# A change to a kernel

A Trainium2 kernel in raw Bass. Each change is traced through the code before it is run; then its result is given, and at the end why.

## The inputs

From the reference program:

~~~python
kernel_name = 'mk_gnn_preln_d2_gnn_r8_b52c8a'
~~~

The reference program's inputs, by name, type and shape:

~~~text
x: float32 [6250, 128]
src: int32 [106250]
dst: int32 [106250]
edge_attr_128: float32 [106250, 128]
edge_weight: float32 [106250]
L0_gnn_W_msg: float32 [384, 128]
L0_gnn_W_self: float32 [128, 128]
L1_gnn_W1_l: float32 [128, 128]
L1_gnn_b1_l: float32 [128]
L1_gnn_W1_r: float32 [128, 128]
L1_gnn_W2_l: float32 [128, 128]
L1_gnn_b2_l: float32 [128]
L1_gnn_W2_r: float32 [128, 128]
~~~

## The kernel

This version passes the check below. Parts that the changes do not touch are left out, as marked.

~~~python
from contextlib import ExitStack
import numpy as np
import concourse.bass as bass
from concourse import mybir
# ... lines 5 to 11 stand in the diff
E = 106250
D = 128
NB = 49
NP = NB * 128
NT = 831
EP = NT * 128
NV = 277
PADN = 6252
FAR = 30000
NWC = 13
# ... lines 22 to 27 stand in the diff
def node_span(e0, e1):
    lo = 0
    while lo < N and 17 * (lo + 1) + spread(lo + 1) <= e0:
        lo += 1
    hi = lo
    while hi < NP and 17 * hi - spread(hi) <= e1:
        hi += 1
    return lo, hi
def cover_blocks():
    out = []
    for g in range(NG):
        lo, hi = node_span(1536 * g, min(1536 * g + 1535, EP - 1))
        hi = min(hi, PADN + 1)
        out.append((lo // 128, min((hi + 127) // 128, NB)))
    out[-1] = (out[-1][0], NB)
    return out
def cand_start(w):
    return int(min(max((68 * w - 1030) // 128, 0), NT - NCAND))
CI, CIO, CI32, CP, CP32, CDUM, CTHR, CT0, CLB, CUB, CC1, CC2 = np.cumsum(
    [0, 128, 128, 32, 1, 1, 1, NWC, NWC, 1, 1, NWC]).tolist()
NCON = CC2 + NWC
KA, KB, KF, KL, KG, KH, KC = np.cumsum([0, 832, 831, 3, 3, 1, 1]).tolist()
NIDX = 2 * NT + NV + NG
NCHK = KC + NWC * NCAND
def constants():
# ... lines 53 to 56 left out
    c[:, CI32:CI32 + 32] = np.arange(32)
    c[:, CP] = p
    c[:, CP32] = p % 32
    c[:, CDUM] = NP + p
    cov = cover_blocks()
    c[:, CLB] = 0
    c[:, CUB] = NP
    for g, (a, b) in enumerate(cov):
        c[g, CLB] = 128 * a
        c[g, CUB] = 128 * b - 1
    for k in range(NWC):
        w = 128 * k + p
        t0 = np.array([cand_start(v) for v in w])
        c[:, CTHR + k] = 4 * w
# ... lines 71 to 74 left out
def layout(x, src, dst, ea, ew, wm, ws, w1l, b1, w1r, w2l, b2, w2r):
# ... lines 76 to 81 left out
    def fold(a):
        return np.ascontiguousarray(a.reshape(NV, 128, 3).transpose(1, 0, 2).reshape(128, NT))
    p = np.arange(128)
    chk = np.zeros((128, NCHK), np.int32)
    chk[:, KA:KA + 832] = dstf[(NT * p)[:, None] + np.arange(832)[None]]
    chk[:, KB:KB + 831] = dstf[(NT * p)[:, None] + 128 + np.arange(831)[None]]
    v = np.minimum(3 * p[:, None] + np.arange(3)[None], NV - 1)
    chk[:, KF:KF + 3] = dstp[384 * v]
    chk[:, KL:KL + 3] = dstp[384 * v + 383]
    g = np.minimum(p, NG - 1)
    chk[:, KG] = dstp[1536 * g]
    chk[:, KH] = dstp[np.minimum(1536 * g + 1535, EP - 1)]
    for k in range(NWC):
# ... lines 95 to 97 left out
    idx = np.zeros((128, NIDX), np.int32)
    idx[:, 0:NT] = fold(srcp)
    idx[:, NT:2 * NT] = fold(dstp)
    idx[:, 2 * NT:2 * NT + NV] = b3[None]
    b3p = np.concatenate([b3, b3[-1:].repeat(4 * NG - NV)])
    idx[:, 2 * NT + NV:2 * NT + NV + NG] = b3p.reshape(NG, 4).T[p // 32]
    return {
        "x": np.concatenate([x, np.zeros((NP - N, D), np.float32)]),
        "ea": np.concatenate([ea, np.zeros((pad, D), np.float32)]),
        "idx": idx,
        "ew": fold(ewp),
        "chk": chk,
        "con": constants(),
        "dsr": dstp.reshape(NT, 128),
        "rec": np.ascontiguousarray(np.stack([srcf, dstf], 1).reshape(-1, 1)),
        "eww": ewp.reshape(EP, 1),
        "wts": np.concatenate([ws, wm[0:D], wm[D:2 * D], wm[2 * D:], w1l.T, w1r.T, w2l.T, w2r.T], 1),
        "bia": np.ascontiguousarray(np.broadcast_to(np.concatenate([b1, b2])[None], (128, 2 * D))),
    }
def build(nc, A, out):
    ctx = ExitStack()
    def sb(name, shape, dt, where=ctx):
        return where.enter_context(nc.sbuf_tensor(name, shape, dt))
    def sem(name):
        return ctx.enter_context(nc.semaphore(name))
    def dram(name, shape, dt):
# ... lines 124 to 129 stand in the diff
    s2_d = dram("s2_d", (NP + 128, 128), F32)
    g1_d = dram("g1_d", (NP, D), F32)
    g2_d = dram("g2_d", (NP, D), F32)
    with ctx:
        ps = [ctx.enter_context(nc.psum_tensor(f"ps{i}", [128, 512], F32)) for i in range(8)]
        H = sb("H", [128, NB, D], F32)
        con = sb("con", [128, NCON], F32)
        idx = sb("idx", [128, NIDX], I32)
        ew = sb("ew", [128, NT], F32)
        W = sb("W", [128, 8, D], F32)
        bia = sb("bia", [128, 2, D], F32)
        flag = sb("flag", [1, 4], I32)
        ones = sb("ones", [128, 128], F32)
        st = sb("st", [128, 2, 7, 6], F32)
        mv = sb("mv", [128, 2, 7, 2], F32)
        ve = sb("ve", [128, 2, 7], F32)
        sd = sb("sd", [128, 2, 7], F32)
        rs = sb("rs", [128, 2, 7], F32)
        nm = sb("nm", [128, 2, 7], F32)
# ... lines 149 to 170 stand in the diff
        sdf = sb("sdf", [128, 1], F32, slo)
        sR = sb("sR", [128, 258], F32, slo)
        sdg = sb("sdg", [128, 128], F32, slo)
        sel = sb("sel", [128, 128], F32, slo)
        stp = sb("stp", [128, 128], F32, slo)
        sfm = sb("sfm", [128, 4], F32, slo)
        sid = sb("sid", [128, 1], I32, slo)
        sO = sb("sO", [128, 258], F32, slo)
        sT = sb("sT", [128, 384], F32, slo)
        sh = sb("sh", [128, 128], F32, slo)
        sx = sb("sx", [128, 128], F32, slo)
        sy = sb("sy", [128, 128], F32, slo)
        sst = sb("sst", [128, 6], F32, slo)
        smv = sb("smv", [128, 2], F32, slo)
        sv = sb("sv", [128, 8], F32, slo)
        slo.close()
# ... lines 187 to 193 stand in the diff
        s_wf = sem("s_wf")
        s_v = sem("s_v")
        s_vp = sem("s_vp")
        s_flag = sem("s_flag")
        s_ve = sem("s_ve")
        s_sq = sem("s_sq")
        s_rs = sem("s_rs")
        s_ln = sem("s_ln")
        s_hst = sem("s_hst")
        s_dc = sem("s_dc")
        s_pd = {g: sem(f"s_pd{g}") for g in (2, 4, 6)}
        s_go = {k: sem("s_go_" + k) for k in ("sp", "act", "dve", "pe", "pool")}
        chain = [0]
        def link(e, ins):
            chain[0] += 1
            ins.then_inc(s_dc, 1)
            e.wait_ge(s_dc, chain[0])
        def blocks(t):
            return t.rearrange("(b p) f -> p b f", p=128)
        hb = blocks(h_d)
        xb = blocks(A["x"])
        rec2 = A["rec"].rearrange("(e two) o -> e (two o)", two=2)
        def common_sp(e):
# ... lines 217 to 223 stand in the diff
            e.dma_start(bia[:, :, :], A["bia"].rearrange("p (k f) -> p k f", f=D)).then_inc(s_lw, 16)
            for c in range(7):
                e.wait_ge(s_ln, c + 1)
                e.dma_start(hb[:, 7 * c:7 * c + 7, :], H[:, 7 * c:7 * c + 7, :]).then_inc(s_hst, 16)
        def common_dve(e):
            e.memset(ones[:, :], 1.0).then_inc(s_dc, 1)
            chain[0] += 1
            e.wait_ge(s_ld, 32)
            thr = con[:, CTHR:CTHR + NWC]
            cand = chk[:, KC:KC + NWC * NCAND].rearrange("p (k c) -> p k c", c=NCAND)
            link(e, e.tensor_tensor(cnd[:, :, :], cand, thr.unsqueeze(2).broadcast_to([128, NWC, NCAND]), ALU.is_lt))
            link(e, e.tensor_reduce(cnt[:, :], cnd[:, :, :], AX.X, ALU.add))
            link(e, e.scalar_tensor_tensor(c1f[:, :], cnt[:, :], -1.0, con[:, CT0:CT0 + NWC], ALU.add, ALU.add))
            link(e, e.tensor_scalar(c1f[:, :], c1f[:, :], 0.0, None, ALU.max))
            e.tensor_copy(c1i[:, :], c1f[:, :]).then_inc(s_c1, 1)
            e.tensor_tensor(wv[:, 0:13], cnt[:, :], con[:, CC1:CC1 + NWC], ALU.is_lt)
            e.tensor_tensor(wv[:, 13:26], cnt[:, :], con[:, CC2:CC2 + NWC], ALU.is_gt)
            e.scalar_tensor_tensor(wv[:, 26:29], chk[:, KL:KL + 3], -31.0, chk[:, KF:KF + 3], ALU.add, ALU.is_gt)
            e.tensor_tensor(wv[:, 29:30], chk[:, KG:KG + 1], con[:, CLB:CLB + 1], ALU.is_lt)
            e.tensor_tensor(wv[:, 30:31], chk[:, KH:KH + 1], con[:, CUB:CUB + 1], ALU.is_gt)
            link(e, e.tensor_tensor(ck1[:, 0:831], chk[:, KA:KA + 831], chk[:, KA + 1:KA + 832], ALU.is_gt))
            e.tensor_reduce(wv[:, 31:32], ck1[:, 0:831], AX.X, ALU.add)
            e.tensor_scalar(ck2[:, 0:831], chk[:, KA:KA + 831], 2, None, ALU.arith_shift_right)
            link(e, e.tensor_scalar(ck3[:, 0:831], chk[:, KB:KB + 831], 2, None, ALU.arith_shift_right))
            link(e, e.tensor_tensor(ck1[:, 0:831], ck2[:, 0:831], ck3[:, 0:831], ALU.is_equal))
            link(e, e.tensor_reduce(wv[:, 32:33], ck1[:, 0:831], AX.X, ALU.add))
# ... lines 250 to 256 stand in the diff
                for b in range(7):
                    last = e.bn_aggr(mv[:, i, b, :], st[:, i, b, :])
                link(e, last)
                e.tensor_scalar(ve[:, i, :], mv[:, i, :, 1], EPS, None, ALU.add).then_inc(s_ve, 1)
            def scale(c):
                i = c % 2
                e.wait_ge(s_sq, c + 1)
                link(e, e.reciprocal(rs[:, i, :], sd[:, i, :]))
                link(e, e.tensor_tensor(tm[:, i, :], rs[:, i, :], rs[:, i, :], ALU.mult))
                link(e, e.tensor_tensor(tm[:, i, :], tm[:, i, :], ve[:, i, :], ALU.mult))
                link(e, e.tensor_scalar(tm[:, i, :], tm[:, i, :], -0.5, 1.5, ALU.mult, ALU.add))
                if c >= 2:
                    e.wait_ge(s_ln, c - 1)
                link(e, e.tensor_tensor(rs[:, i, :], rs[:, i, :], tm[:, i, :], ALU.mult))
                e.scalar_tensor_tensor(nm[:, i, :], mv[:, i, :, 0], -1.0, rs[:, i, :], ALU.mult, ALU.mult)\
                    .then_inc(s_rs, 1)
            stats(0)
            for c in range(7):
                if c + 1 < 7:
                    stats(c + 1)
                if c == 1:
                    e.wait_ge(s_vp, 1)
                    e.tensor_copy(flag[0:1, 0:1], ps[7][0:1, 0:1]).then_inc(s_flag, 1)
                scale(c)
                if c == 3:
                    e.wait_ge(s_rf, 16 * NWC)
                    link(e, e.tensor_tensor(rcm[:, :, :], rows[:, :, :],
                                            thr.unsqueeze(2).broadcast_to([128, NWC, 128]), ALU.is_lt))
                    link(e, e.tensor_reduce(cnt[:, :], rcm[:, :, :], AX.X, ALU.add))
                    link(e, e.scalar_tensor_tensor(c1f[:, :], c1f[:, :], 128.0, cnt[:, :], ALU.mult, ALU.add))
                    e.tensor_scalar(pos[:, :], c1f[:, :], 2.0, None, ALU.mult).then_inc(s_pos, 1)
        def common_act(e):
            def root(c):
                e.wait_ge(s_ve, c + 1)
                e.activation(sd[:, c % 2, :], ve[:, c % 2, :], ACT.Sqrt).then_inc(s_sq, 1)
            def apply(c):
                e.wait_ge(s_rs, c + 1)
                for b in range(7):
                    last = e.activation(H[:, 7 * c + b, :], H[:, 7 * c + b, :], ACT.Relu,
                                        bias=nm[:, c % 2, b:b + 1], scale=rs[:, c % 2, b:b + 1])
                last.then_inc(s_ln, 1)
# ... lines 298 to 302 left out
        def common_pe(e):
            e.wait_ge(s_v, 1)
            e.matmul(ps[7][0:1, 0:1], vt[:, 0:1], ones[:, 0:1], start=True, stop=True).then_inc(s_vp, 1)
        def common_pool(e):
# ... lines 307 to 311 left out
            for k in range(NWC):
                e.indirect_dma_start(win[:, k, :], None, A["rec"], bass.IndirectOffsetOnAxis(pos[:, k:k + 1], 0))\
                    .then_inc(s_wf, 16)
        def choose(e, general, direct):
            e.wait_ge(s_flag, 1)
            bad = e.value_load(flag[0:1, 0:1], min_val=0, max_val=1 << 24)
            with e.If(bad > 0):
                general(e)
            with e.Else():
                direct(e)
        def turns():
# ... lines 323 to 365 left out
            def mm(o, n, lhs, rhs, start, stop):
                return ("pe", lambda e, b: e.matmul(ps[3][:, o:o + n], lhs, rhs, start=start, stop=stop,
                                                    skip_group_check=True))
# ... lines 369 to 408 left out
            last = sage(s2_d, g2_d, 6) + [
# ... lines 410 to 432 left out
        def general(me):
            def run(e):
                if me in ("sp", "pool"):
                    e.wait_ge(s_hst, 16 * 7)
                if me == "pool":
                    e.wait_ge(s_wf, 16 * NWC)
                if me == "pe":
                    e.wait_ge(s_lw, 32)
                if me == "dve":
                    e.wait_ge(s_wf, 16 * NWC)
                    e.wait_ge(s_ln, 7)
                    e.wait_ge(s_lw, 32)
                groups = turns()
                def body(g, n, steps, i):
                    for s, (who, f) in enumerate(steps):
                        if who == me:
                            if g + s:
                                e.wait_ge(s_go[me], 16)
                                e.sem_clear(s_go[me])
                            ins = f(e, i)
                            if who == "pool":
                                ins.then_inc(s_pd[g], 16)
                                own = sum(w == "pool" for w, _ in steps)
                                nth = sum(w == "pool" for w, _ in steps[:s + 1])
                                e.wait_ge(s_pd[g], i * (16 * own) + 16 * nth)
                                e.sem_inc(s_go[steps[(s + 1) % len(steps)][0]], 16)
                            elif s + 1 < len(steps):
                                ins.then_inc(s_go[steps[s + 1][0]], 16)
                            elif n == 1:
                                ins.then_inc(s_go[groups[g + 1][1][0][0] if g + 1 < len(groups) else "sp"], 16)
                            else:
                                ins.then_inc(s_go[steps[0][0]], 16)
                for g, (n, steps) in enumerate(groups):
                    if any(who == me for who, _ in steps):
                        if n == 1:
                            body(g, n, steps, 0)
                        else:
                            with e.Fori(0, n) as i:
                                body(g, n, steps, i)
                    if n > 1 and steps[0][0] == me and groups[g + 1][1][0][0] != me:
                        e.wait_ge(s_go[me], 16)
                        e.sem_clear(s_go[me])
                        e.sem_inc(s_go[groups[g + 1][1][0][0]], 16)
# ... lines 476 to 505 stand in the diff
    import concourse.bacc as bacc
    from concourse.bass_utils import run_bass_kernel_spmd
    arrays = {"in_" + k: np.ascontiguousarray(v) for k, v in layout(*[np.asarray(inputs[k]) for k in NAMES]).items()}
    nc = bacc.Bacc("TRN2", target_bir_lowering=False, num_devices=1)
    A = {k[3:]: nc.dram_tensor(k, v.shape, mybir.dt.from_np(v.dtype), kind="ExternalInput").ap()
         for k, v in arrays.items()}
    out = nc.dram_tensor("out", (N, D), F32, kind="ExternalOutput").ap()
    build(nc, A, out)
    r = run_bass_kernel_spmd(nc, [arrays], core_ids=[0])
    return r.results[0]["out"]
~~~

## The check

Each version is built for the chip and then run in the instruction-level simulator with its race detector on. The run must end, and the outputs must be finite and agree with the reference within bounds. A version can fail by a data race, a semaphore race, a deadlock, NaN or inf, wrong values, a read of memory that it has not written, or a refusal by the build. The simulator fills memory that was never written with NaN and refuses most reads of bytes that still belong to an earlier tile. The race detector takes semaphore waits and drains, with what follows from them, as order. Queue order serves between TensorE's matmuls and transposes, except in the row-tile case below; on another engine it does not order a compute instruction's write after an earlier compute instruction's read, whatever the distance. It also counts as data races, when nothing orders them, two engines on one PSUM bank and 32-partition quadrant, reads included; two matmuls from different row tiles of one tiling mode into one bank and quadrant; and two Pool instructions in which different Q7 cores both read or both write the same 16 partitions, the cores being counted from each operand's start partition. A wait on an engine's compute instruction covers its earlier compute instructions. Most reads of SBUF or PSUM bytes last written under another tensor's name are refused, padding included.

## Change 1, to the kernel above

~~~diff
--- before.py
+++ after.py
@@ -5,7 +5,9 @@
 from concourse.alu_op_type import AluOpType as ALU
 F32 = mybir.dt.float32
 I32 = mybir.dt.int32
+F32R = mybir.dt.float32r
 BF16 = mybir.dt.bfloat16
+U8 = mybir.dt.uint8
 ACT = mybir.ActivationFunctionType
 AX = mybir.AxisListType
 N = 6250
@@ -22,6 +24,14 @@
 NCAND = 18
 NG = 70
 EPS = 1e-5
+ND = 3
+NPR = 8
+NCOV = 6
+NU = 4
+NK = 3
+QG = 7
+NPAIR = 784
+NCH = 25
 def spread(n):
     f = min(max(n / N, 0.0), 1.0)
     return 6.0 * (2 * 50000 * f * (1 - f)) ** 0.5 + 60
@@ -124,6 +134,7 @@
         return nc.dram_tensor(name, shape, dt, kind="Internal").ap()
     h_d = dram("h_d", (NP, D), F32)
     x1_d = dram("x1_d", (NP, D), F32)
+    c_d = dram("c_d", (NCH, 128, NB, 256), U8)
     cnt_d = dram("cnt_d", (NWC * 512, 1), F32)
     s0_d = dram("s0_d", (NP + 128, 258), F32)
     s1_d = dram("s1_d", (NP + 128, 128), F32)
@@ -149,22 +160,65 @@
         tm = sb("tm", [128, 2, 7], F32)
         ident = con[:, CI:CI + 128]
         iota = con[:, CIO:CIO + 128]
+        cnt = sb("cnt", [128, NWC], F32)
+        c1f = sb("c1f", [128, NWC], F32)
+        c1i = sb("c1i", [128, NWC], I32)
+        wv = sb("wv", [128, 64], F32)
+        vt = sb("vt", [128, 1], F32)
+        pos = sb("pos", [128, NWC], I32)
+        invc = sb("invc", [128, NB], F32)
+        drel = sb("drel", [128, NT], F32)
+        l0 = ExitStack()
+        Dt = sb("Dt", [128, ND, 12, 257], F32, l0)
+        Sw = sb("Sw", [128, ND, 12, 32], F32, l0)
+        Pt = sb("Pt", [128, NPR, 257], F32, l0)
+        AB = sb("AB", [128, 2, 257], F32, l0)
+        Tb = sb("Tb", [128, 2, 384], F32, l0)
+        OH = sb("OH", [128, 2, NCOV, 128], F32, l0)
+        xt = sb("xt", [128, 3, 128], F32, l0)
+        x1 = sb("x1", [128, 3, 128], F32, l0)
+        tt = sb("tt", [128, 2, 128], F32, l0)
+        rowid = sb("rowid", [128, NG], F32, l0)
+        keyT = sb("keyT", [128, NWC * 128], F32, l0)
+        remT = sb("remT", [128, NWC * 128], F32, l0)
+        i196 = sb("i196", [128, 196], BF16, l0)
+        i128 = sb("i128", [128, 128], BF16, l0)
+        Jt = sb("Jt", [128, 8, 196], BF16, l0)
+        Rt = sb("Rt", [128, 8, 128], BF16, l0)
+        cn49 = sb("cn49", [NB, 128], F32, l0)
+        cnq = sb("cnq", [128, NWC, 4], F32, l0)
+        late = ExitStack()
+        Cb = sb("Cb", [128, 2, NB, 256], U8, late)
+        late.close()
+        early = ExitStack()
+        rows = sb("rows", [128, NWC, 128], I32, early)
+        rcm = sb("rcm", [128, NWC, 128], F32, early)
+        win = sb("win", [128, NWC, 256], I32, early)
+        wdl = sb("wdl", [128, NWC, 128], F32, early)
+        wky = sb("wky", [128, NWC, 128], F32, early)
+        early.close()
+        l0.close()
         pre = ExitStack()
         chk = sb("chk", [128, NCHK], I32, pre)
         ck1 = sb("ck1", [128, 832], F32, pre)
         ck2 = sb("ck2", [128, 832], I32, pre)
         ck3 = sb("ck3", [128, 832], I32, pre)
         cnd = sb("cnd", [128, NWC, NCAND], F32, pre)
-        cnt = sb("cnt", [128, NWC], F32, pre)
-        c1f = sb("c1f", [128, NWC], F32, pre)
-        c1i = sb("c1i", [128, NWC], I32, pre)
-        wv = sb("wv", [128, 64], F32, pre)
-        vt = sb("vt", [128, 1], F32, pre)
-        rows = sb("rows", [128, NWC, 128], I32, pre)
-        rcm = sb("rcm", [128, NWC, 128], F32, pre)
-        pos = sb("pos", [128, NWC], I32, pre)
-        win = sb("win", [128, NWC, 256], I32, pre)
         pre.close()
+        l1 = ExitStack()
+        hi = sb("hi", [128, NB, D], F32R, l1)
+        lo = sb("lo", [128, NB, D], F32R, l1)
+        Ut = sb("Ut", [128, NU, QG, 512], U8, l1)
+        Kt = sb("Kt", [128, NK, QG, 512], F32R, l1)
+        aT = sb("aT", [128, 2, 512], F32, l1)
+        hT = sb("hT", [128, 2, 128], F32, l1)
+        ut = sb("ut", [128, 2, 128], F32, l1)
+        xe = sb("xe", [128, 2, 128], F32, l1)
+        x2 = sb("x2", [128, 3, 128], F32, l1)
+        mxs = sb("mxs", [128, NB], F32, l1)
+        sms = sb("sms", [128, NB], F32, l1)
+        lns = sb("lns", [128, NB], F32, l1)
+        l1.close()
         slo = ExitStack()
         sdt = sb("sdt", [128, 2], I32, slo)
         swt = sb("swt", [128, 1], F32, slo)
@@ -187,7 +241,7 @@
         s_ld = sem("s_ld")
         s_li = sem("s_li")
         s_lw = sem("s_lw")
-        s_x = [sem(f"s_x{i}") for i in range(7)]
+        s_xc = [sem(f"s_xc{i}") for i in range(7)]
         s_c1 = sem("s_c1")
         s_rf = sem("s_rf")
         s_pos = sem("s_pos")
@@ -217,7 +271,7 @@
             e.dma_start(con[:, :], A["con"]).then_inc(s_ld, 16)
             e.dma_start(chk[:, :], A["chk"]).then_inc(s_ld, 16)
             for c in range(7):
-                e.dma_start(H[:, 7 * c:7 * c + 7, :], xb[:, 7 * c:7 * c + 7, :]).then_inc(s_x[c], 16)
+                e.dma_start(H[:, 7 * c:7 * c + 7, :], xb[:, 7 * c:7 * c + 7, :]).then_inc(s_xc[c], 16)
             e.dma_start(idx[:, :], A["idx"]).then_inc(s_li, 16)
             e.dma_start(ew[:, :], A["ew"]).then_inc(s_li, 16)
             e.dma_start(W[:, :, :], A["wts"].rearrange("p (k f) -> p k f", f=D)).then_inc(s_lw, 16)
@@ -250,7 +304,7 @@
             e.tensor_reduce(vt[:, :], wv[:, 0:33], AX.X, ALU.add).then_inc(s_v, 1)
             def stats(c):
                 i = c % 2
-                e.wait_ge(s_x[c], 16)
+                e.wait_ge(s_xc[c], 16)
                 for b in range(7):
                     last = e.bn_stats(st[:, i, b, :], H[:, 7 * c + b, :])
                 link(e, last)
@@ -476,30 +530,570 @@
                 if me == "sp":
                     e.wait_ge(s_go[me], 16)
             return run
-        plain = {}
-        for k in ("sp", "act", "pe", "dve", "pool"):
-            plain[k] = general(k)
+        tasks = []
+        def task(**parts):
+            tasks.append(parts)
+        cover = cover_blocks()
+        first = [min(g for g in range(NG) if cover[g][0] <= b < cover[g][1]) for b in range(NB)]
+        final = [max(g for g in range(NG) if cover[g][0] <= b < cover[g][1]) for b in range(NB)]
+        assert max(final[b] - first[b] + 1 for b in range(NB)) <= NCOV
+        thr = con[:, CTHR:CTHR + NWC]
+        s_ga = [sem(f"s_ga{i}") for i in range(ND)]
+        s_ea = [sem(f"s_ea{i}") for i in range(ND)]
+        s_xt = [sem(f"s_xt{i}") for i in range(3)]
+        s_xs = [sem(f"s_xs{i}") for i in range(3)]
+        s_cs = [sem(f"s_cs{i}") for i in range(2)]
+        s_one, s_sw, s_p1, s_pe, s_oh, s_p2, s_ab, s_tr, s_tb, s_li0, s_rd, s_x1, s_q2, s_r2, s_h1 = [
+            sem(n) for n in ("s_one", "s_sw", "s_p1", "s_pe", "s_oh", "s_p2", "s_ab", "s_tr", "s_tb", "s_li0", "s_rd",
+                             "s_x1", "s_q2", "s_r2", "s_h1")]
+        s_tab, s_tt, s_te, s_cn, s_cr, s_jr, s_cm, s_ce = [
+            sem(n) for n in ("s_tab", "s_tt", "s_te", "s_cn", "s_cr", "s_jr", "s_cm", "s_ce")]
+        def group_tiles(g):
+            return min(12, NT - 12 * g)
+        def whole(used, unit, n):
+            return unit * (used // n + 1)
+        def tables(e):
+            T = [128, NWC, 128]
+            e.wait_ge(s_li, 32)
+            base = idx[:, 2 * NT:2 * NT + NV]
+            e.tensor_tensor(drel[:, :].rearrange("p (v j) -> p v j", j=3),
+                            idx[:, NT:2 * NT].rearrange("p (v j) -> p v j", j=3),
+                            base.unsqueeze(2).broadcast_to([128, NV, 3]), ALU.subtract)
+            e.tensor_scalar(rowid[:, :], idx[:, 2 * NT + NV:2 * NT + NV + NG], con[:, CP32:CP32 + 1], None, ALU.add)
+            e.tensor_copy(i128[:, :], iota)
+            e.tensor_copy(i196[:, 0:128], iota)
+            e.tensor_scalar(i196[:, 128:196], iota[:, 0:68], 128.0, None, ALU.add)
+            link(e, e.memset(Dt[:, :, :, 256:257], 1.0))
+            e.sem_inc(s_one, 1)
+        def tables2(e):
+            T = [128, NWC, 128]
+            e.wait_ge(s_wf, 16 * NWC)
+            w = win[:, :, :].rearrange("p k (s two) -> p k s two", two=2)
+            link(e, e.tensor_tensor(wdl[:, :, :], w[:, :, :, 1], thr.unsqueeze(2).broadcast_to(T), ALU.subtract))
+            for j in range(4):
+                link(e, e.tensor_scalar(wky[:, :, :], wdl[:, :, :], float(j), None, ALU.is_equal))
+                link(e, e.tensor_reduce(cnq[:, :, j], wky[:, :, :], AX.X, ALU.add))
+            e.sem_inc(s_cn, 1)
+            link(e, e.tensor_scalar(wky[:, :, :], wdl[:, :, :], 3.0, 512.0, ALU.is_gt, ALU.mult))
+            link(e, e.tensor_tensor(wdl[:, :, :], wdl[:, :, :], wky[:, :, :], ALU.add))
+            link(e, e.tensor_scalar(rows[:, :, :], w[:, :, :, 0], 7, 2, ALU.arith_shift_right,
+                                    ALU.logical_shift_left))
+            link(e, e.tensor_tensor(wdl[:, :, :], wdl[:, :, :], rows[:, :, :], ALU.add))
+            link(e, e.tensor_scalar(rows[:, :, :], w[:, :, :, 0], 127, None, ALU.bitwise_and))
+            link(e, e.tensor_copy(wky[:, :, :], rows[:, :, :]))
+            e.sem_inc(s_tab, 1)
+        def cnt_out(e):
+            e.wait_ge(s_cn, 1)
+            e.dma_start(cnt_d.rearrange("(k p j) o -> p k (j o)", p=128, j=4), cnq[:, :, :]).then_inc(s_cr, 16)
+            e.wait_ge(s_cr, 16)
+            e.dma_start(cn49[:, :], cnt_d[0:NP, :].rearrange("(b p) o -> b (p o)", p=128)).then_inc(s_cr, 16)
+        def cnt_flip(e):
+            e.wait_ge(s_cr, 32)
+            e.wait_ge(s_te, 8)
+            e.transpose(ps[7][:, 0:NB], cn49[:, :], ident[0:NB, 0:NB]).then_inc(s_tt, 1)
+        def cnt_inv(e):
+            e.wait_ge(s_tt, 9)
+            link(e, e.tensor_scalar(invc[:, :], ps[7][:, 0:NB], 1.0, None, ALU.max))
+            link(e, e.reciprocal(invc[:, :], invc[:, :]))
+        task(dve=tables)
+        task(dve=tables2, sp=cnt_out)
+        def flip_tables(i):
+            src, dst = ((wdl, keyT), (wky, remT))[i % 2]
+            k0 = 4 * (i // 2)
+            n = min(4, NWC - k0)
+            def pe(e):
+                if i == 0:
+                    e.wait_ge(s_tab, 1)
+                if i >= 1:
+                    e.wait_ge(s_te, i)
+                for k in range(n):
+                    last = e.transpose(ps[7][:, 128 * k:128 * k + 128], src[:, k0 + k, :], ident)
+                last.then_inc(s_tt, 1)
+            def act(e):
+                e.wait_ge(s_tt, i + 1)
+                e.activation(dst[:, 128 * k0:128 * (k0 + n)], ps[7][:, 0:128 * n], ACT.Copy).then_inc(s_te, 1)
+            task(pe=pe, act=act)
+        def load_group(g):
+            s = g % ND
+            def sp(e):
+                if g >= ND:
+                    e.wait_ge(s_p1, g - ND + 1)
+                n = group_tiles(g)
+                for v in range(n // 3):
+                    e0 = 1536 * g + 384 * v
+                    e.dma_start(Dt[:, s, 3 * v:3 * v + 3, 128:256],
+                                A["ea"][e0:e0 + 384, :].rearrange("(p j) f -> p j f", j=3)).then_inc(s_ea[s], 16)
+            def pool(e):
+                if g == 0:
+                    e.wait_ge(s_hst, 16 * 7)
+                    e.wait_ge(s_li, 32)
+                if g >= ND:
+                    e.wait_ge(s_p1, g - ND + 1)
+                for t in range(group_tiles(g)):
+                    c = 12 * g + t
+                    e.indirect_dma_start(Dt[:, s, t, 0:128], None, h_d, bass.IndirectOffsetOnAxis(idx[:, c:c + 1], 0))\
+                        .then_inc(s_ga[s], 16)
+            def dve(e):
+                if g >= ND:
+                    e.wait_ge(s_p1, g - ND + 1)
+                for t in range(group_tiles(g)):
+                    c = 12 * g + t
+                    last = e.tensor_scalar(Sw[:, s, t, :], con[:, CI32:CI32 + 32], drel[:, c:c + 1], ew[:, c:c + 1],
+                                           ALU.is_equal, ALU.mult)
+                last.then_inc(s_sw, 1)
+            task(sp=sp, pool=pool, dve=dve)
+        def level1(g):
+            s = g % ND
+            nw = group_tiles(g) // 3
+            def pe(e):
+                if g == 0:
+                    e.wait_ge(s_one, 1)
+                e.wait_ge(s_ga[s], 192 * (g // ND) + 16 * group_tiles(g))
+                e.wait_ge(s_ea[s], 64 * (g // ND) + 16 * nw)
+                e.wait_ge(s_sw, g + 1)
+                if g >= 2:
+                    e.wait_ge(s_pe, g - 1)
+                for j in range(3):
+                    for i in range(nw):
+                        t = 3 * i + j
+                        last = e.matmul(ps[g % 2][32 * i:32 * i + 32, 0:257], Sw[:, s, t, :], Dt[:, s, t, :],
+                                        start=(j == 0), stop=(j == 2), skip_group_check=True)
+                last.then_inc(s_p1, 1)
+            def act(e):
+                e.wait_ge(s_p1, g + 1)
+                if g >= NPR:
+                    gone = sum(first[b] <= g - NPR for b in range(NB))
+                    assert all(final[b] < g for b in range(gone))
+                    e.wait_ge(s_p2, gone)
+                e.activation(Pt[0:32 * nw, g % NPR, :], ps[g % 2][0:32 * nw, 0:257], ACT.Copy).then_inc(s_pe, 1)
+            task(pe=pe, act=act)
+        def block_sum(b):
+            gs = range(first[b], final[b] + 1)
+            def rows_in(g):
+                return 32 * (group_tiles(g) // 3)
+            def dve(e):
+                if b >= 2:
+                    e.wait_ge(s_p2, b - 1)
+                for i, g in enumerate(gs):
+                    n = rows_in(g)
+                    last = e.tensor_scalar(OH[0:n, b % 2, i, :], iota[0:n, :], 128.0 * b, rowid[0:n, g:g + 1],
+                                           ALU.add, ALU.is_equal)
+                last.then_inc(s_oh, 1)
+            def pe(e):
+                e.wait_ge(s_oh, b + 1)
+                e.wait_ge(s_pe, final[b] + 1)
+                if b >= 1:
+                    e.wait_ge(s_ab, b)
+                for i, g in enumerate(gs):
+                    n = rows_in(g)
+                    last = e.matmul(ps[2][:, 0:257], OH[0:n, b % 2, i, :], Pt[0:n, g % NPR, :],
+                                    start=(i == 0), stop=(i == len(gs) - 1))
+                last.then_inc(s_p2, 1)
+            def act(e):
+                e.wait_ge(s_p2, b + 1)
+                if b >= 2:
+                    e.wait_ge(s_tr, b - 1)
+                    e.wait_ge(s_rd, b - 1)
+                e.activation(AB[:, b % 2, :], ps[2][:, 0:257], ACT.Copy).then_inc(s_ab, 1)
+            def sp(e):
+                if b >= 3:
+                    e.wait_ge(s_rd, b - 2)
+                e.dma_start(xt[:, b % 3, :], A["x"][128 * b:128 * b + 128, :]).then_inc(s_xt[b % 3], 16)
+            task(dve=dve, pe=pe, act=act, sp=sp)
+        def block_flip(b):
+            def pe(e):
+                if b == 0:
+                    e.wait_ge(s_ln, 7)
+                e.wait_ge(s_ab, b + 1)
+                if b >= 1:
+                    e.wait_ge(s_tb, b)
+                for o, t in enumerate((AB[:, b % 2, 0:128], AB[:, b % 2, 128:256], H[:, b, :])):
+                    last = e.transpose(ps[3][:, 128 * o:128 * o + 128], t, ident)
+                last.then_inc(s_tr, 1)
+            def act(e):
+                e.wait_ge(s_tr, b + 1)
+                if b >= 2:
+                    e.wait_ge(s_li0, b - 1)
+                e.activation(Tb[:, b % 2, :], ps[3][:, 0:384], ACT.Copy).then_inc(s_tb, 1)
+            task(pe=pe, act=act)
+        def block_mix(b):
+            def pe(e):
+                if b == 0:
+                    e.wait_ge(s_lw, 32)
+                e.wait_ge(s_tb, b + 1)
+                if b >= 1:
+                    e.wait_ge(s_rd, b)
+                T = Tb[:, b % 2, :]
+                e.matmul(ps[4][:, 0:256], T[:, 256:384], W[:, 0:2, :].rearrange("p k f -> p (k f)"), start=True,
+                         stop=False, skip_group_check=True)
+                e.matmul(ps[4][:, 0:128], T[:, 0:128], W[:, 2, :], start=False, stop=False, skip_group_check=True)
+                e.matmul(ps[4][:, 0:128], T[:, 128:256], W[:, 3, :], start=False, stop=True, skip_group_check=True)\
+                    .then_inc(s_li0, 1)
+            def dve(e):
+                i = b % 2
+                e.wait_ge(s_li0, b + 1)
+                e.wait_ge(s_xt[b % 3], whole(b, 16, 3))
+                if b == 0:
+                    e.wait_ge(s_ln, 7)
+                link(e, e.scalar_tensor_tensor(tt[:, i, :], ps[4][:, 128:256], AB[:, i, 256:257], xt[:, b % 3, :],
+                                               ALU.mult, ALU.add))
+                if b >= 3:
+                    e.wait_ge(s_xs[b % 3], 16 * (b // 3))
+                    e.wait_ge(s_h1, b - 2)
+                link(e, e.tensor_tensor(x1[:, b % 3, :], tt[:, i, :], ps[4][:, 0:128], ALU.add))
+                e.sem_inc(s_rd, 1)
+                link(e, e.bn_stats(st[:, i, 0, :], x1[:, b % 3, :]))
+                link(e, e.bn_aggr(mv[:, i, 0, :], st[:, i, 0, :]))
+                if b >= 2:
+                    e.wait_ge(s_q2, b - 1)
+                e.tensor_scalar(ve[:, i, 0:1], mv[:, i, 0, 1:2], EPS, None, ALU.add).then_inc(s_x1, 1)
+            def sp(e):
+                e.wait_ge(s_x1, b + 1)
+                e.dma_start(x1_d[128 * b:128 * b + 128, :], x1[:, b % 3, :]).then_inc(s_xs[b % 3], 16)
+            def act(e):
+                e.wait_ge(s_x1, b + 1)
+                if b >= 2:
+                    e.wait_ge(s_r2, b - 1)
+                e.activation(sd[:, b % 2, 0:1], ve[:, b % 2, 0:1], ACT.Sqrt).then_inc(s_q2, 1)
+            task(pe=pe, dve=dve, sp=sp, act=act)
+        def block_norm(b):
+            i = b % 2
+            def dve(e):
+                e.wait_ge(s_q2, b + 1)
+                if b >= 2:
+                    e.wait_ge(s_h1, b - 1)
+                link(e, e.reciprocal(rs[:, i, 0:1], sd[:, i, 0:1]))
+                link(e, e.scalar_tensor_tensor(tm[:, i, 0:1], rs[:, i, 0:1], ve[:, i, 0:1], rs[:, i, 0:1],
+                                               ALU.mult, ALU.mult))
+                link(e, e.tensor_scalar(tm[:, i, 0:1], tm[:, i, 0:1], -0.5, 1.5, ALU.mult, ALU.add))
+                link(e, e.tensor_tensor(rs[:, i, 0:1], rs[:, i, 0:1], tm[:, i, 0:1], ALU.mult))
+                e.scalar_tensor_tensor(nm[:, i, 0:1], mv[:, i, 0, 0:1], -1.0, rs[:, i, 0:1], ALU.mult, ALU.mult)\
+                    .then_inc(s_r2, 1)
+            def act(e):
+                e.wait_ge(s_r2, b + 1)
+                if b == 0:
+                    e.wait_ge(s_hst, 16 * 7)
+                e.activation(H[:, b, :], x1[:, b % 3, :], ACT.Relu, bias=nm[:, i, 0:1], scale=rs[:, i, 0:1])\
+                    .then_inc(s_h1, 1)
+            task(dve=dve, act=act)
+        def count_pair(k):
+            ws = (2 * k, 2 * k + 1)
+            def dve(e):
+                if k == 0:
+                    e.wait_ge(s_te, 8)
+                if k >= 4:
+                    e.wait_ge(s_cm, k - 3)
+                for w in ws:
+                    e.tensor_scalar(Jt[:, w % 8, :], i196[:, :], keyT[:, w:w + 1], None, ALU.is_equal)
+                    last = e.tensor_scalar(Rt[:, w % 8, :], i128[:, :], remT[:, w:w + 1], None, ALU.is_equal)
+                last.then_inc(s_jr, 1)
+            def pe(e):
+                e.wait_ge(s_jr, k + 1)
+                if k >= 2:
+                    e.wait_ge(s_ce, k - 1)
+                for j, w in enumerate(ws):
+                    last = e.matmul(ps[5 + k % 2][:, 196 * j:196 * j + 196], Rt[:, w % 8, :], Jt[:, w % 8, :],
+                                    start=True, stop=True)
+                last.then_inc(s_cm, 1)
+            def act(e):
+                c, o = k // 32, 8 * (k % 32)
+                e.wait_ge(s_cm, k + 1)
+                if k % 32 == 0 and c >= 2:
+                    e.wait_ge(s_cs[c % 2], 16 * (c // 2))
+                e.activation(Cb[:, c % 2, :, o:o + 8].rearrange("p q (w d) -> p q w d", d=4),
+                             ps[5 + k % 2][:, 0:392].rearrange("p (w q d) -> p q w d", w=2, d=4),
+                             ACT.Copy).then_inc(s_ce, 1)
+            def sp(e):
+                c = k // 32
+                e.wait_ge(s_ce, k + 1)
+                n = 256 if c < NCH - 1 else 128
+                e.dma_start(c_d[c][:, :, 0:n], Cb[:, c % 2, :, 0:n]).then_inc(s_cs[c % 2], 16)
+            if k % 32 == 31 or k == NPAIR - 1:
+                task(dve=dve, pe=pe, act=act, sp=sp)
+            else:
+                task(dve=dve, pe=pe, act=act)
+        pair = [0]
+        def pairs_to(n):
+            while pair[0] < min(n, NPAIR):
+                count_pair(pair[0])
+                pair[0] += 1
+        G0 = 4
+        for g in range(ND):
+            load_group(g)
+        for i in range(8):
+            flip_tables(i)
+        for g in range(NG):
+            level1(g)
+            if g + ND < NG:
+                load_group(g + ND)
+            quota = [max(0, round(NPAIR * (g - G0 + (i + 1) / 4) / (NG - 2 - G0))) for i in range(4)]
+            pairs_to(quota[0])
+            for b in [b for b in range(NB) if final[b] == g]:
+                block_sum(b)
+                pairs_to(quota[1])
+                block_flip(b)
+                pairs_to(quota[2])
+                block_mix(b)
+                pairs_to(quota[3])
+                block_norm(b)
+            pairs_to(quota[3])
+            if g == 1:
+                task(pe=cnt_flip, dve=cnt_inv)
+        assert pair[0] == NPAIR
+        s_u = [sem(f"s_u{i}") for i in range(NU)]
+        s_ka, s_kv, s_dm, s_hl, s_hv, s_ht, s_he, s_ge, s_ll, s_y, s_mx, s_ex, s_lg, s_v2, s_o, s_xr = [
+            sem(n) for n in ("s_ka", "s_kv", "s_dm", "s_hl", "s_hv", "s_ht", "s_he", "s_ge", "s_ll", "s_y", "s_mx",
+                             "s_ex", "s_lg", "s_v2", "s_o", "s_xr")]
+        s_xl = [sem(f"s_xl{i}") for i in range(3)]
+        s_out = sem("s_out")
+        NQG = NB // QG
+        CH = [(512 * c, min(512, NP - 512 * c)) for c in range(13)]
+        NI = NQG * len(CH)
+        def caster(i):
+            return "dve" if i % 7 in (1, 3, 5) else "act"
+        nth = []
+        for i in range(2 * NI):
+            nth.append(sum(caster(j) == caster(i) for j in range(i)) + 1)
+        def cast_done(e, i):
+            e.wait_ge(s_kv if caster(i) == "dve" else s_ka, nth[i])
+        def place(i):
+            L, r = divmod(i, NI)
+            return L, r // NQG, r % NQG
+        def load_counts(i):
+            L, c, qg = place(i)
+            def sp(e):
+                if i == 0:
+                    e.wait_ge(s_cs[0], 16 * 13)
+                    e.wait_ge(s_cs[1], 16 * 12)
+                    e.wait_ge(s_h1, NB)
+                if i >= NU:
+                    cast_done(e, i - NU)
+                n = CH[c][1]
+                for h in range((n + 255) // 256):
+                    m = min(256, n - 256 * h)
+                    last = e.dma_start(Ut[:, i % NU, :, 256 * h:256 * h + m],
+                                       c_d[2 * c + h][:, QG * qg:QG * qg + QG, 0:m]).then_inc(s_u[i % NU], 16)
+            task(sp=sp)
+        ucount = {}
+        tot = [0] * NU
+        for i in range(2 * NI):
+            n = CH[place(i)[1]][1]
+            tot[i % NU] += 16 * ((n + 255) // 256)
+            ucount[i] = tot[i % NU]
+        def cast(i):
+            L, c, qg = place(i)
+            n = CH[c][1]
+            src = Ut[:, i % NU, :, 0:n]
+            dst = Kt[:, i % NK, :, 0:n]
+            def go(e):
+                e.wait_ge(s_u[i % NU], ucount[i])
+                if i >= NK:
+                    e.wait_ge(s_dm, i - NK + 1)
+                if caster(i) == "dve":
+                    e.tensor_copy(dst, src).then_inc(s_kv, 1)
+                else:
+                    e.activation(dst, src, ACT.Copy).then_inc(s_ka, 1)
+            task(**{caster(i): go})
+        def split(L, j):
+            n = 7 * L + j
+            sl = slice(7 * j, 7 * j + 7)
+            def act(e):
+                if n == 0:
+                    e.wait_ge(s_h1, NB)
+                    for k in range(3):
+                        e.wait_ge(s_xs[k], 16 * len(range(k, NB, 3)))
+                    e.wait_ge(s_cs[0], 16 * 13)
+                    e.wait_ge(s_cs[1], 16 * 12)
+                if j == 0 and L == 1:
+                    e.wait_ge(s_y, NB)
+                    e.wait_ge(s_dm, NI)
+                e.activation(hi[:, sl, :], H[:, sl, :], ACT.Copy).then_inc(s_hl, 1)
+            def dve(e):
+                if n == 0:
+                    e.wait_ge(s_h1, NB)
+                    for k in range(3):
+                        e.wait_ge(s_xs[k], 16 * len(range(k, NB, 3)))
+                    e.wait_ge(s_cs[0], 16 * 13)
+                    e.wait_ge(s_cs[1], 16 * 12)
+                if j == 0 and L == 1:
+                    e.wait_ge(s_y, NB)
+                    e.wait_ge(s_dm, NI)
+                e.wait_ge(s_hl, n + 1)
+                e.tensor_tensor(lo[:, sl, :], H[:, sl, :], hi[:, sl, :].bitcast(F32), ALU.subtract)\
+                    .then_inc(s_hv, 1)
+            task(act=act, dve=dve)
+        def dense(i):
+            L, c, qg = place(i)
+            n = CH[c][1]
+            k = L * len(CH) + c
+            def pe(e):
+                cast_done(e, i)
+                if c == 0:
+                    e.wait_ge(s_hv, 7 * L + qg + 1)
+                if qg == 0 and k >= 2:
+                    e.wait_ge(s_ge, k - 1)
+                for j in range(QG):
+                    q = QG * qg + j
+                    for part in (hi, lo):
+                        last = e.matmul(ps[k % 2][:, 0:n], part[:, q, :], Kt[:, i % NK, j, 0:n],
+                                        start=(q == 0 and part is hi), stop=(q == NB - 1 and part is lo))
+                last.then_inc(s_dm, 1)
+            task(pe=pe)
+        def take(L, c):
+            k = L * len(CH) + c
+            n = CH[c][1]
+            def dve(e):
+                e.wait_ge(s_dm, NQG * (k + 1))
+                if k >= 2:
+                    e.wait_ge(s_ll, L * NB + 4 * c - 4 if c >= 1 else NB - 1)
+                e.tensor_copy(aT[:, k % 2, 0:n], ps[k % 2][:, 0:n]).then_inc(s_ge, 1)
+            task(dve=dve)
+        def turn_h(L, b):
+            m = L * NB + b
+            def pe(e):
+                if m >= 1:
+                    e.wait_ge(s_he, m)
+                e.transpose(ps[2][:, 0:128], H[:, b, :], ident).then_inc(s_ht, 1)
+            def act(e):
+                e.wait_ge(s_ht, m + 1)
+                if m >= 2:
+                    e.wait_ge(s_ll, m - 1)
+                e.activation(hT[:, m % 2, :], ps[2][:, 0:128], ACT.Copy).then_inc(s_he, 1)
+            def sp(e):
+                if b >= 3:
+                    e.wait_ge(s_v2, b - 2)
+                e.dma_start(x2[:, b % 3, :], x1_d[128 * b:128 * b + 128, :]).then_inc(s_xl[b % 3], 16)
+            if L == 0:
+                task(pe=pe, act=act)
+            else:
+                task(pe=pe, act=act, sp=sp)
+        def apply_w(L, b):
+            m = L * NB + b
+            c = b // 4
+            k = L * len(CH) + c
+            wl = 4 + 2 * L
+            def pe(e):
+                e.wait_ge(s_he, m + 1)
+                e.wait_ge(s_ge, k + 1)
+                if m >= 2:
+                    e.wait_ge(s_y, m - 1)
+                o = 128 * (b % 4)
+                p = ps[3 + m % 2]
+                e.matmul(p[:, 0:128], aT[:, k % 2, o:o + 128], W[:, wl, :], start=True, stop=True)
+                e.matmul(p[:, 128:256], hT[:, m % 2, :], W[:, wl + 1, :], start=True, stop=True).then_inc(s_ll, 1)
+            def dve(e):
+                p = ps[3 + m % 2]
+                e.wait_ge(s_ll, m + 1)
+                u = ut[:, m % 2, :]
+                link(e, e.scalar_tensor_tensor(u, p[:, 0:128], invc[:, b:b + 1], bia[:, L, :], ALU.mult, ALU.add))
+                if L == 0:
+                    link(e, e.tensor_tensor(u, u, p[:, 128:256], ALU.add))
+                    e.tensor_scalar(H[:, b, :], u, 0.0, None, ALU.max).then_inc(s_y, 1)
+                else:
+                    link(e, e.tensor_tensor(u, u, p[:, 128:256], ALU.add))
+                    e.sem_inc(s_y, 1)
+                    e.tensor_reduce(mxs[:, b:b + 1], u, AX.X, ALU.max, negate=True).then_inc(s_mx, 1)
+                    e.wait_ge(s_xl[b % 3], whole(b, 16, 3))
+                    e.wait_ge(s_mx, b + 1)
+                    e.scalar_tensor_tensor(H[:, b, :], u, mxs[:, b:b + 1], x2[:, b % 3, :], ALU.add, ALU.add)\
+                        .then_inc(s_v2, 1)
+            def act(e):
+                e.wait_ge(s_mx, b + 1)
+                if b >= 2:
+                    e.wait_ge(s_ex, b - 1)
+                e.activation(xe[:, b % 2, :], ut[:, m % 2, :], ACT.Exp, bias=mxs[:, b:b + 1],
+                             accum_out=sms[:, b:b + 1]).then_inc(s_ex, 1)
+            if L == 0:
+                task(pe=pe, dve=dve)
+            else:
+                task(pe=pe, dve=dve, act=act)
+        def finish(j, b0, b1):
+            def act(e):
+                e.wait_ge(s_ex, b1)
+                e.activation(lns[:, b0:b1], sms[:, b0:b1], ACT.Ln).then_inc(s_lg, 1)
+            def dve(e):
+                e.wait_ge(s_lg, j + 1)
+                e.wait_ge(s_v2, b1)
+                for b in range(b0, b1):
+                    last = e.tensor_scalar(H[:, b, :], H[:, b, :], lns[:, b:b + 1], None, ALU.subtract)
+                last.then_inc(s_o, 1)
+            def sp(e):
+                e.wait_ge(s_o, j + 1)
+                full = min(b1, NB - 1)
+                if full > b0:
+                    e.dma_start(blocks(out[128 * b0:128 * full, :]), H[:, b0:full, :]).then_inc(s_out, 16)
+                if b1 == NB:
+                    e.dma_start(out[128 * (NB - 1):N, :], H[0:N - 128 * (NB - 1), NB - 1, :]).then_inc(s_out, 16)
+            task(act=act, dve=dve, sp=sp)
+        for i in range(NU):
+            load_counts(i)
+        for j in range(7):
+            split(0, j)
+        todo = []
+        nfin = [0]
+        ncast = [0]
+        def casts_to(n):
+            while ncast[0] < min(n, 2 * NI):
+                cast(ncast[0])
+                if ncast[0] + NU < 2 * NI:
+                    load_counts(ncast[0] + NU)
+                ncast[0] += 1
+        for L in range(2):
+            for c in range(len(CH)):
+                k = L * len(CH) + c
+                for qg in range(NQG):
+                    i = NQG * k + qg
+                    casts_to(i + NK - 1)
+                    dense(i)
+                    if todo:
+                        todo.pop(0)()
+                take(L, c)
+                while todo:
+                    todo.pop(0)()
+                for b in range(4 * c, min(4 * c + 4, NB)):
+                    turn_h(L, b)
+                    todo.append(lambda L=L, b=b: apply_w(L, b))
+                if L == 1 and c % 2 == 1:
+                    def fin(c=c):
+                        finish(nfin[0], 4 * c - 4, 4 * c + 4)
+                        nfin[0] += 1
+                    todo.append(fin)
+            while todo:
+                todo.pop(0)()
+            if L == 0:
+                for j in range(7):
+                    split(1, j)
+        finish(nfin[0], 48, 49)
+        nfin[0] += 1
+        def direct(me):
+            def run(e):
+                for parts in tasks:
+                    if me in parts:
+                        parts[me](e)
+                if me == "sp":
+                    e.wait_ge(s_out, 16 * nfin[0])
+            return run
         with nc.Block() as block:
             @block.sync
             def _(e):
                 common_sp(e)
-                plain["sp"](e)
+                choose(e, general("sp"), direct("sp"))
             @block.scalar
             def _(e):
                 common_act(e)
-                plain["act"](e)
+                choose(e, general("act"), direct("act"))
             @block.tensor
             def _(e):
                 common_pe(e)
-                plain["pe"](e)
+                choose(e, general("pe"), direct("pe"))
             @block.gpsimd
             def _(e):
                 common_pool(e)
-                plain["pool"](e)
+                choose(e, general("pool"), direct("pool"))
             @block.vector
             def _(e):
                 common_dve(e)
-                plain["dve"](e)
+                choose(e, general("dve"), direct("dve"))
 NAMES = ["x", "src", "dst", "edge_attr_128", "edge_weight", "L0_gnn_W_msg", "L0_gnn_W_self", "L1_gnn_W1_l",
          "L1_gnn_b1_l", "L1_gnn_W1_r", "L1_gnn_W2_l", "L1_gnn_b2_l", "L1_gnn_W2_r"]
 def kernel(**inputs):
~~~

### Trace

1. The diff, in order.
   - Dtypes F32R and U8, and constants ND=3, NPR=8, NU=4, NK=3, NPAIR=784, NCH=25.
   - DRAM `c_d`.
   - SBUF scopes: `l0` (Dt to cnq), with `late` (Cb) and `early` (rows to wky) sharing one start above it. `pre`, `l1` and `slo` all start at `l0`'s base.
   - `s_x` is renamed `s_xc` at its three uses.
   - First phase: `tables`, `tables2`, the count path on ps[7], `flip_tables`, `load_group`, `level1` (ps[0..1]), `block_sum` (ps[2]), `block_flip` (ps[3]), `block_mix` (ps[4]), `block_norm`, `count_pair` (ps[5..6]).
   - Second phase: `load_counts`, `cast`, `split`, `dense`, `take`, `turn_h`, `apply_w`, `finish`.
   - `choose` now picks `general` or `direct` on every engine.

2. Space. `l0` is about 85352 bytes: Dt 37008, Sw 4608, Pt 8224, AB 2056, Tb 3072, OH 6144, xt 1536, x1 1536, tt 1024, rowid 280, keyT and remT 13312, the small ones 6552. Early adds 39936. `l1` is about 116812. With about 48 KiB persistent, the peak is near 173 KB, well under the roughly 208 KiB that the Trainium skill's SBUF page gives.

3. `pre` over Dt. Does a load into Dt overtake reads of chk? `choose` waits on `s_flag`, incremented by DVE after every chk and cnd read. Closed. `early` over Cb: the first Cb write is ACT's pair 0 behind `s_cm`, behind `s_jr`, which follows `tables2` on DVE; PE's flips precede it too. Closed.

4. Loads and `level1`. g=0 expects 192 on `s_ga[0]` and 64 on `s_ea[0]`; g=69 has 3 tiles, so 192*23+48 and 64*23+16. Slot reuse waits `s_p1 >= g-2`, exactly group g-3. ps[g%2] waits `s_pe >= g-1`, exactly g-2. Column 256 is filled by the linked memset before `s_one`. The three starts per bank fall in separate quadrants. Closed.

5. Block chain.
   - b=2: OH waits `s_p2>=1`; AB waits `s_tr>=1` and `s_rd>=1`.
   - b=3: x1[0] waits `s_xs[0]>=16` and `s_h1>=1`.
   - b=48: `s_xs[0]>=256`, so store 45 is done. `s_xt` wants 16*17, the seventeenth load of that slot.
   - ps[4]'s start covers 256 columns, and the next two matmuls add on 0:128. That suits the Trainium skill's PSUM page, where, among plain matmuls, only a start clears bits. The closing K=32 matmul in ps[2] belongs to another tiling mode than the K=128 ones. These places hold.

6. `count_pair`. Jt and Rt hold 8 windows; k=4 waits `s_cm>=1`. k=64 (c=2) waits `s_cs[0]>=16`. Final pair 783 gives c=24, n=128. Totals are 13 and 12 stores, matching 16*13 and 16*12. BF16 holds indices to 195 exactly. No mismatch.

7. Start of the second phase. Ut sits in `l1` after hi and lo, at offset 50176 with 3584 bytes a slot, so slot 3 is 60928 to 64512. x1 lies in `l0` at about 62648 to 64184. Is the DMA read of x1 finished before `load_counts(3)` writes there? SP waited only at i == 0:
   `e.wait_ge(s_cs[0], 16 * 13)`, `e.wait_ge(s_cs[1], 16 * 12)`, `e.wait_ge(s_h1, NB)`.
   `s_h1` covers ACT's read of x1, not the store `e.dma_start(x1_d[...], x1[:, b % 3, :])`. Stores 46, 47 and 48 finish on `s_xs`, which only ACT and DVE await, in `split`. Loads 0 to 3 do not depend on `split`. The Trainium skill's DMA page says DMAs of one queue are not ordered and only the full completion count shows landing. Small allocation padding cannot move x1 out of slot 3. That is a write after an unordered DMA read. Other Ut overlaps (AB, Tb, OH, xt, tt) close through `s_h1`'s chain.

8. `take`. k=2 waits `s_ll>=4`; at L=1, c=0 it waits 48, and at c=1 it waits 49, which is block 48 of chunk 12. `dense` waits `s_ge>=k-1` per bank, and casts wait `s_dm>=i-2`. Those close.

9. `apply_w`, L=1: `ut` has two slots. DVE writes `u`, and ACT reads it in `e.activation(xe..., ut[:, m % 2, :], ACT.Exp, ...).then_inc(s_ex, 1)`. Does DVE's write for b+2 wait for that read? Chunk c=0: b=0 has m=49, slot 1; b=2 has m=51, slot 1.
   - DVE at b=2 waits `s_ll>=52`, then writes.
   - PE for m=51 waits `s_he>=52`, `s_ge>=14`, `s_y>=50`.
   - ACT's `s_he` 52 comes from `turn_h(1,2)`. The loop calls `turn_h` for b=0..3 before any queued `apply_w`, so that increment precedes Exp(0) in ACT's order and says nothing about it.
   - `s_y` is DVE's, raised before ACT is even released by `s_mx`.
   - `s_xl` follows loads; x2 slots 0 to 2 need no such wait.
   DVE has no `s_ex` wait; ACT's own `e.wait_ge(s_ex, b - 1)` protects xe only. Could DVE's casts join ACT by chance? They wait on `s_u` and `s_dm`, and SP's reload waits may touch an ACT cast, but within one chunk nothing forces ACT's Exp before the second following block. Late `todo` entries drain in a plain `while`, which adds none. A second unordered write after read.

10. Rest. `finish` has six spans of 8 plus block 48, seven output DMAs, and `16 * nfin[0]` = 112, which agrees. The s_mx wait precedes DVE's use of mxs. No cycle appears, as each wait refers to an earlier task or an earlier stage of its own.

11. Weighing. Two places lack an ordering edge: Ut slot 3 over x1 while its last stores may be reading, and `ut` rewritten by DVE while ACT's Exp may be reading. The detector judges by missing order rather than timing, and the Ut one is met first. No refusal or deadlock is found ahead of them. The forecast is a data race.

Verdict before the run: it fails with a data race (chance of passing: 9 in 100).

### Result

The version deadlocked.

~~~text
DeadlockException: Deadlock detected!
simulate(): machine quiescent with 42 timeline(s) still parked — deadlock:
  core 0 I-10148: parked on SemWait { wait: SyncWait { sync_type: semaphore, id: 178, ant_name: Some("s_he"), wait_mode: sem_ge_imm, wait_value: Some(3), wait_reg: None }, receive_overhead_ns: 29 }
  core 0 I-23113: parked on SemWait { wait: SyncWait { sync_type: semaphore, id: 180, ant_name: Some("s_ll"), wait_mode: sem_ge_imm, wait_value: Some(1), wait_reg: None }, recei
~~~

## Why change 1 failed

Another version passed the same check. Against the failing version:

~~~diff
--- before.py
+++ after.py
@@ -1045,13 +1045,17 @@
                     i = NQG * k + qg
                     casts_to(i + NK - 1)
                     dense(i)
-                    if todo:
-                        todo.pop(0)()
+                    for _ in range(2):
+                        if todo:
+                            todo.pop(0)()
                 take(L, c)
                 while todo:
                     todo.pop(0)()
-                for b in range(4 * c, min(4 * c + 4, NB)):
-                    turn_h(L, b)
+                bs = list(range(4 * c, min(4 * c + 4, NB)))
+                turn_h(L, bs[0])
+                for b in bs:
+                    if b + 1 in bs:
+                        todo.append(lambda L=L, b=b: turn_h(L, b + 1))
                     todo.append(lambda L=L, b=b: apply_w(L, b))
                 if L == 1 and c % 2 == 1:
                     def fin(c=c):
~~~

The first four-block batch in the second phase closes a cycle between PE and ACT. The loop `for b in range(4 * c, min(4 * c + 4, NB)): turn_h(L, b)` puts all four transposes on PE before any `apply_w`, which it only queues in `todo`.

With L=0, ACT's copy for m=2 first executes `e.wait_ge(s_ll, m - 1)`, which is `s_ll >= 1`. Only `apply_w(0, 0)` on PE supplies that increment. PE must first pass `turn_h(0, 3)`, whose `e.wait_ge(s_he, m)` is `s_he >= 3`. That third increment is the one ACT is holding back. The message prints I-10148 on `s_he` at 3 and I-23113 on `s_ll` at 1. It does not name the engines: DVE's part of `apply_w(0, 0)` also waits for `s_ll >= 1`, so the second line may be DVE's wait or ACT's, and the cycle starves both. The rule is in the code: each engine runs its stream in order.

The repair issues only `turn_h(L, bs[0])` at once, then queues `turn_h(L, b + 1)` before `apply_w(L, b)`. PE therefore runs turns 0 and 1, apply 0, turn 2, apply 1, turn 3. Apply 0 now precedes the turn that needs `s_he >= 3`, so the cycle is cured. Popping two entries per `dense` only spreads the longer queue, since the `while todo` loop drains it anyway.

A chip would hang too: the Trainium skill's page on debugging hangs names unsatisfiable semaphore waits as a cause.

The trace in hindsight. Step 10 went wrong with "No cycle appears, as each wait refers to an earlier task". `turn_h` for m=2 waits on `s_ll`, raised by `apply_w` for m=0, a later task. Step 9 even noted that four `turn_h` calls precede every queued `apply_w`, but never ran ACT's `e.wait_ge(s_ll, m - 1)` in that order.

Step 9's missing order on `ut` exists in the failing order, though no run reached it, but its example b=2 is false. PE's `dense` just before `apply_w(1, 2)` waits for an ACT cast that follows Exp(0) on ACT, so "nothing forces ACT's Exp before the second following block" is wrong there. The gap is at b=3 over Exp(1), where the cast awaited just before is DVE's. The passing version closes it: Exp(b) now precedes the turn of b+2 on ACT, and PE's `s_he` wait carries that order to DVE through `s_ll`.

Step 7's address overlap recounts correctly and its lines remain in the passing version, yet no race was reported there. It cited the DMA page too broadly: that page says that, within one queue of one SDMA engine, when a later descriptor completes, an earlier one has finished reading, though not writing. The store reads x1 and the load writes Ut, both issued from SP. That guarantee likely explains the clean result, and calling this a certain fault was unsupported.

Step 4 miscounted the starts in `level1`: a full group has `nw` = 4, so four matmuls start in a bank, not three. They still fall in separate quadrants, so its conclusion holds.

To carry over. When a software pipeline issues a batch of producers before their consumers, compare the batch size with the buffer depth: run each engine's stream in issue order and check that no slot-free wait needs a consumer queued behind the batch.
